# A change to a kernel

A Trainium2 kernel in Tile for eight cores. Each change is traced through the code before it is run; then its result is given, and at the end why.

## The inputs

From the reference program:

~~~python
kernel_name = 'mk_seq_preln_d1_jaxref_r8_752ed8'
~~~

The reference program's inputs, by name, type and shape, before any split over the cores:

~~~text
L0_attn_x: bfloat16 [8, 512, 128]
L0_attn_W_spec: bfloat16 [128, 128]
L0_attn_W_decay: bfloat16 [128, 64]
L0_attn_b_decay: bfloat16 [64]
L0_attn_freqs: bfloat16 [64]
L0_attn_W_out: bfloat16 [128, 128]
L0_ffn_w_q: bfloat16 [128, 2048]
L0_ffn_bn_gamma: bfloat16 [2048]
L0_ffn_bn_beta: bfloat16 [2048]
L0_ffn_keys: bfloat16 [8, 32, 2, 128]
L0_ffn_down_embed: bfloat16 [1024, 128]
L0_ffn_up_embed: bfloat16 [1024, 128]
~~~

## The kernel

This version passes the check below. Lines that stand in the diff are not repeated here, as marked.

~~~python
import math
from contextlib import ExitStack
from concourse import mybir
A = mybir.AluOpType
AF = mybir.ActivationFunctionType
AX = mybir.AxisListType
f32 = mybir.dt.float32
f16 = mybir.dt.float16
bf = mybir.dt.bfloat16
i32 = mybir.dt.int32
MAGIC = 12582912.0
def input_shard_spec():
    return {"L0_attn_x": (("core_a", "core_b", "hbm"), None, None)}
def kernel(tc, ins, outs):
    nc = tc.nc
    V, G, S, T = nc.vector, nc.gpsimd, nc.scalar, nc.tensor
    out = outs[0]
    groups = [list(range(8))]
    with tc.sbuf_pool(name="sb", bufs=1) as p, tc.sbuf_pool(name="wk", bufs=4) as wk, \
            tc.psum_pool(name="ps", bufs=1) as pp:
        def mm(name):
            return pp.tile([128, 512], f32, name=name, tag="mm", bufs=6)
        def tr(name, shape):
# ... lines 24 to 31 stand in the diff
            ld(fr[i * 64:i * 64 + 64, :], ins["L0_attn_freqs"].rearrange("(f o) -> f o", o=1))
        wsp = p.tile([128, 128], bf, name="wsp")
        ld(wsp[:], ins["L0_attn_W_spec"][:, :])
        wdc = p.tile([128, 64], bf, name="wdc")
        ld(wdc[:], ins["L0_attn_W_decay"][:, :])
        for i in range(2):
            ld(bd[i * 64:i * 64 + 64, :], ins["L0_attn_b_decay"].rearrange("(f o) -> f o", o=1))
        wq = p.tile([128, 2048], bf, name="wq")
        ld(wq[:], ins["L0_ffn_w_q"][:, :])
        wo = p.tile([128, 128], bf, name="wo")
        ld(wo[:], ins["L0_attn_W_out"][:, :])
        wos = p.tile([128, 128], bf, name="wos")
        ld(wos[0:64, :], ins["L0_attn_W_out"][64:128, :])
        ld(wos[64:128, :], ins["L0_attn_W_out"][0:64, :])
        ky = p.tile([128, 4, 128], bf, name="ky")
        ld(ky[:], ins["L0_ffn_keys"].rearrange("h k e d -> (h k e) d").rearrange("(q p) d -> p q d", p=128))
        dn = p.tile([128, 8, 128], bf, name="dn")
        ld(dn[:], ins["L0_ffn_down_embed"].rearrange("(q p) d -> p q d", p=128))
        gb = p.tile([32, 128], bf, name="gb")
        ld(gb[0:16, :], ins["L0_ffn_bn_gamma"].rearrange("(c p) -> c p", p=128))
        ld(gb[16:32, :], ins["L0_ffn_bn_beta"].rearrange("(c p) -> c p", p=128))
# ... lines 53 to 66 stand in the diff
            pid_i = p.tile([128, 128], i32, name="pid_i")
            G.iota(pid_i[:], [[1, 128]], base=0, channel_multiplier=-1)
            mhalf = p.tile([128, 2], f32, name="mhalf")
            G.memset(mhalf[:], -0.5)
            sgn = p.tile([128, 1], f32, name="sgn")
            G.memset(sgn[0:64, :], -sc2)
            G.memset(sgn[64:128, :], sc2)
            hpi = p.tile([128, 1], f32, name="hpi")
            G.memset(hpi[:], 0.5 * math.pi)
            ones_bf = p.tile([128, 1], bf, name="ones_bf")
# ... lines 77 to 143 stand in the diff
                us = mm(f"uss{c}")
                T.matmul(us[0:64, 0:256], lhsT=wsp[:, 64:128], rhs=xT1[c][:], start=True, stop=True)
                T.matmul(us[64:128, 0:256], lhsT=wsp[:, 0:64], rhs=xT1[c][:], start=True, stop=True)
                uu = mm(f"ups{c}")
                T.matmul(uu[:, 0:256], lhsT=wsp[:], rhs=xT1[c][:], start=True, stop=True)
                dd_ = mm(f"dps{c}")
                for i in range(2):
                    T.matmul(dd_[i * 64:i * 64 + 64, 0:256], lhsT=wdc[:], rhs=xT1[c][:], start=True, stop=True)
                ups.append(uu)
                uss.append(us)
                dps.append(dd_)
                th.append(p.tile([128, 256], f32, name=f"th{c}"))
# ... lines 156 to 166 stand in the diff
            y1 = [p.tile([128, 256], bf, name=f"y1{c}") for c in range(2)]
# ... lines 168 to 180 stand in the diff
                for c in range(4):
                    T.transpose(tw[:, c, :], wq[:, (b * 4 + c) * 128:(b * 4 + c) * 128 + 128], ident[:])
                S.copy(wqT[:, b * 4:b * 4 + 4, :], tw[:])
            prep_wq(0)
            prep_wq(1)
            readout(0)
            V.tensor_tensor_scan(gg[:, sl[1]], dec[1][:], m1[1][:], gg[:, 255:256], A.mult, A.add)
# ... lines 188 to 220 stand in the diff
            for k in range(4):
                T.matmul(tps[k][:], lhsT=csb[:, 0:128], rhs=wq[:, k * 512:k * 512 + 512], start=True, stop=True)
            for c in range(16):
                T.matmul(sps[:, c:c + 1], lhsT=wq[:, c * 128:c * 128 + 128], rhs=csb[:, 128:129], start=True, stop=True, skip_group_check=True)
            for k in range(4):
                ks_ = slice(k * 512, k * 512 + 512)
                if k % 2 == 1:
                    tsb = p.tile([128, 512], bf, name=f"tsb{k}")
                    S.copy(tsb[:], tps[k][:])
                    V.tensor_tensor(prod[:, ks_], tsb[:], wq[:, ks_], A.mult)
                else:
# ... lines 232 to 253 stand in the diff
            V.tensor_tensor(ms[:], mu, mu, A.mult)
            var = p.tile([128, 16], f32, name="var")
            V.tensor_tensor(var[:], tot[:, 16:32], ms[:], A.subtract)
            V.tensor_scalar(var[:], var[:], 0.0, None, A.max)
            lv = p.tile([128, 16], f32, name="lv")
# ... lines 259 to 315 stand in the diff
                m8 = wk.tile([128, 16, 8], f32, name="m8")
# ... lines 317 to 335 stand in the diff
                    V.max(v8[:, h, :], cs[:, h, :])
                src = wk.tile([128, 3, 64], f16, name="src")
                v8i = v8[:].bitcast(i32).rearrange("p a b -> p (a b)")
# ... lines 339 to 406 stand in the diff
~~~

## The check

Each version is built for the chip and then run in the instruction-level simulator with its race detector on. The run must end, and the outputs must be finite and agree with the reference within bounds. A version can fail by a data race, a semaphore race, a deadlock, NaN or inf, wrong values, a read of memory that it has not written, or a refusal by the build. The simulator fills memory that was never written with NaN and refuses most reads of bytes that still belong to an earlier tile. Tile gives a tile its slot at its first write; tiles of one tag take their slots in the order in which the code first writes them, while other ready work may be reordered; a deadlock over slots is found when the kernel is built.

## Change 1, to the kernel above

~~~diff
--- before.py
+++ after.py
@@ -24,8 +24,9 @@
             return pp.tile(shape, bf, name=name, tag="tr", bufs=2)
         def ld(dst, src):
             nc.sync.dma_start(out=dst, in_=src)
-        x_sb = p.tile([128, 4, 128], bf, name="x_sb")
-        ld(x_sb[:], ins["L0_attn_x"][0].rearrange("(t p) d -> p t d", p=128))
+        x_sb = p.tile([128, 2, 2, 128], bf, name="x_sb")
+        for c in range(2):
+            ld(x_sb[:, c, :, :], ins["L0_attn_x"][0, c * 256:c * 256 + 256, :].rearrange("(p i) d -> p i d", i=2))
         fr = p.tile([128, 1], bf, name="fr")
         bd = p.tile([128, 1], bf, name="bd")
         for i in range(2):
@@ -53,14 +54,14 @@
         up = p.tile([128, 16, 128], bf, name="up")
         for i in range(2):
             ld(up[i * 64:i * 64 + 64, :, :], ins["L0_ffn_up_embed"].rearrange("(a b) d -> a b d", b=16))
-        every = p.tile([128, 8, 32], f32, name="every")
-        mine = p.tile([128, 32], f32, name="mine")
-        eo = [p.tile([128, 8, 128], bf, name=f"eo{t}") for t in range(4)]
-        mo = [p.tile([128, 128], bf, name=f"mo{t}") for t in range(4)]
+        every = p.tile([128, 8, 33], f32, name="every")
+        mine = p.tile([128, 33], f32, name="mine")
+        eo = [p.tile([64, 8, 256], bf, name=f"eo{t}") for t in range(4)]
+        mo = [p.tile([64, 256], bf, name=f"mo{t}") for t in range(4)]
         ET = mybir.EngineType
         sc2 = 2.0 * math.pi * (1.0 - 1e-6)
-        with tc.collective(replica_groups=groups, shared_outs=[every[:]] + [e[:] for e in eo], sems=5) as cc, ExitStack() as order:
-            order.enter_context(tc.manual_schedule(engines={ET.PE, ET.Activation, ET.DVE, ET.Pool}))
+        with tc.collective(replica_groups=groups, shared_outs=[every[:]] + [e[:] for e in eo], sems=5) as cc, \
+                tc.manual_schedule(engines={ET.PE, ET.Activation, ET.DVE, ET.Pool}):
             S.preload_act_table_set("silu_and_others")
             ti = p.tile([128, 512], i32, name="ti")
             G.iota(ti[:], [[1, 512]], base=0, channel_multiplier=0)
@@ -77,67 +78,55 @@
             G.memset(ones_bf[:], 1.0)
             eps = p.tile([128, 1], f32, name="eps")
             G.memset(eps[:], 1e-5)
-            one1 = p.tile([1, 128], bf, name="one1")
-            G.memset(one1[:], 1.0)
             ident = p.tile([128, 128], bf, name="ident")
             V.tensor_scalar(ident[:], pid_i[:], 0, None, A.is_equal)
-            def ln_stats(src, name, c):
+            def ln_stats(src, name, c, on_pool):
                 st = p.tile([128, 2, 6], f32, name=name + f"st{c}")
                 mv = p.tile([128, 2, 2], f32, name=name + f"mv{c}")
                 for i in range(2):
                     V.bn_stats(st[:, i, :], src(2 * c + i))
                 for i in range(2):
                     V.bn_aggr(mv[:, i, :], st[:, i, :])
+                rs = p.tile([128, 2], f32, name=name + f"rs{c}")
                 ve = p.tile([128, 2], f32, name=name + f"ve{c}")
-                V.tensor_scalar(ve[:], mv[:, :, 1], 1e-5, None, A.add)
-                rs = p.tile([128, 2], f32, name=name + f"rs{c}")
-                G.tensor_tensor(rs[:], ve[:], mhalf[:], A.pow)
+                if on_pool:
+                    V.tensor_scalar(ve[:], mv[:, :, 1], 1e-5, None, A.add)
+                    G.tensor_tensor(rs[:], ve[:], mhalf[:], A.pow)
+                else:
+                    S.activation(ve[:], mv[:, :, 1], AF.Ln, bias=eps[:, 0:1])
+                    S.activation(rs[:], ve[:], AF.Exp, scale=-0.5)
                 return mv, rs
             def ln_apply(dst, src, mr, c):
                 for i in range(2):
                     V.tensor_scalar(dst(2 * c + i), src(2 * c + i), mr[0][:, i, 0:1], mr[1][:, i:i + 1], A.subtract, A.mult)
             def xt(t):
-                return x_sb[:, t, :]
+                return x_sb[:, t // 2, t % 2, :]
             xn1 = p.tile([128, 4, 128], bf, name="xn1")
             def xn1t(t):
                 return xn1[:, t, :]
-            l1 = [ln_stats(xt, "l1", 0)]
+            l1 = [ln_stats(xt, "l1", c, True) for c in range(2)]
             frf = p.tile([128, 1], f32, name="frf")
             V.tensor_scalar(frf[:], fr[:], 0.1, 1.0 / (2.0 * math.pi), A.mult, A.mult)
             cyc = p.tile([128, 512], f32, name="cyc")
             S.activation(cyc[:], ti[:], AF.Copy, scale=frf[:, 0:1])
-            l1.append(ln_stats(xt, "l1", 1))
+            tp1 = [tr(f"tp1{c}", [128, 2, 128]) for c in range(2)]
+            xT1 = [p.tile([128, 256], bf, name=f"xT1{c}") for c in range(2)]
+            for c in range(2):
+                ln_apply(xn1t, xt, l1[c], c)
+                for i in range(2):
+                    T.transpose(tp1[c][:, i, :], xn1[:, 2 * c + i, :], ident[:])
+                S.copy(xT1[c][:].rearrange("d (p i) -> d i p", i=2), tp1[c][:])
             rnd = p.tile([128, 512], f32, name="rnd")
             V.tensor_scalar(rnd[:], cyc[:], MAGIC, None, A.add)
             nr = p.tile([128, 512], f32, name="nr")
             V.scalar_tensor_tensor(nr[:], rnd[:], MAGIC, cyc[:], A.subtract, A.subtract)
-            Sn = p.tile([128, 512], bf, name="Sn")
-            S.activation(Sn[:], nr[:], AF.Sin, scale=sgn[:, 0:1])
-            tp1 = [tr(f"tp1{c}", [128, 2, 128]) for c in range(2)]
-            xT1 = [p.tile([128, 256], bf, name=f"xT1{c}") for c in range(2)]
-            for c in range(2):
-                ln_apply(xn1t, xt, l1[c], c)
-                for i in range(2):
-                    T.transpose(tp1[c][:, i, :], xn1[:, 2 * c + i, :], ident[:])
             ab = p.tile([128, 512], f32, name="ab")
             V.tensor_scalar(ab[:].bitcast(i32), nr[:].bitcast(i32), 0x7FFFFFFF, None, A.bitwise_and)
-            S.copy(xT1[0][:], tp1[0][:].rearrange("p a b -> p (a b)"))
-            Cc = p.tile([128, 512], bf, name="Cc")
-            S.activation(Cc[:], ab[:], AF.Sin, scale=-sc2, bias=hpi[:, 0:1])
-            V.tensor_copy(xT1[1][:], tp1[1][:].rearrange("p a b -> p (a b)"))
             bdf = p.tile([128, 1], f32, name="bdf")
             V.tensor_scalar(bdf[:], bd[:], 0.5, None, A.mult)
-            kidx = p.tile([128, 16, 32], i32, name="kidx")
-            G.iota(kidx[:], [[0, 16], [1, 32]], base=0, channel_multiplier=0)
-            io64i = p.tile([128, 64, 2], i32, name="io64i")
-            G.iota(io64i[:], [[1, 64], [0, 2]], base=0, channel_multiplier=0)
-            io64 = p.tile([128, 64, 2], f16, name="io64")
-            G.tensor_copy(io64[:], io64i[:])
-            ident16 = p.tile([128, 128], f16, name="ident16")
-            G.tensor_copy(ident16[:], ident[:])
-            xn2 = p.tile([128, 4, 129], bf, name="xn2")
-            G.memset(xn2[:, :, 128:129], 1.0)
             gg = p.tile([128, 512], bf, name="gg")
+            Sn = p.tile([128, 512], bf, name="Sn")
+            Cc = p.tile([128, 512], bf, name="Cc")
             ups, uss, dps, m1, m2, th, dec = [], [], [], [], [], [], []
             sl = [slice(0, 256), slice(256, 512)]
             for c in range(2):
@@ -156,11 +145,17 @@
                 dec.append(p.tile([128, 256], f32, name=f"dec{c}"))
                 m1.append(p.tile([128, 256], bf, name=f"m1{c}"))
                 m2.append(p.tile([128, 256], bf, name=f"m2{c}"))
+                S.activation(Sn[:, sl[c]], nr[:, sl[c]], AF.Sin, scale=sgn[:, 0:1])
+                S.activation(Cc[:, sl[c]], ab[:, sl[c]], AF.Sin, scale=-sc2, bias=hpi[:, 0:1])
                 S.activation(th[c][:], dd_[:, 0:256], AF.Tanh, scale=0.5, bias=bdf[:, 0:1])
+            S.preload_act_table_set("natural_log_exp_and_others")
             for c in range(2):
                 V.tensor_tensor(m2[c][:], uss[c][:, 0:256], Sn[:, sl[c]], A.mult)
                 V.tensor_tensor(m1[c][:], ups[c][:, 0:256], Cc[:, sl[c]], A.mult)
-                V.tensor_scalar(dec[c][:], th[c][:], 0.5, 0.5, A.mult, A.add)
+                if c == 0:
+                    V.tensor_scalar(dec[c][:], th[c][:], 0.5, 0.5, A.mult, A.add)
+                else:
+                    G.tensor_scalar(dec[c][:], th[c][:], 0.5, 0.5, A.mult, A.add)
                 V.tensor_tensor(m1[c][:], m1[c][:], m2[c][:], A.add)
                 if c == 0:
                     V.tensor_tensor_scan(gg[:, sl[0]], dec[0][:], m1[0][:], 0.0, A.mult, A.add)
@@ -168,13 +163,19 @@
             y2 = [p.tile([128, 256], bf, name=f"y2{c}") for c in range(2)]
             aps = [mm(f"aps{c}") for c in range(2)]
             def readout(c):
+                for h in range(2):
+                    for r in range(2):
+                        hh = slice(h * 64, h * 64 + 64)
+                        T.matmul(aps[c][r * 64:r * 64 + 64, h * 128:h * 128 + 128], lhsT=ident[hh, hh], rhs=x_sb[hh, c, r, :],
+                                 start=True, stop=False, skip_group_check=True)
                 V.tensor_tensor(y1[c][:], gg[:, sl[c]], Cc[:, sl[c]], A.mult)
                 V.tensor_tensor(y2[c][:], gg[:, sl[c]], Sn[:, sl[c]], A.mult)
-                for i in range(2):
-                    o = aps[c][:, i * 128:i * 128 + 128]
-                    T.matmul(o, lhsT=ident[:], rhs=x_sb[:, 2 * c + i, :], start=True, stop=False)
-                    T.matmul(o, lhsT=y1[c][:, i * 128:i * 128 + 128], rhs=wo[:], start=False, stop=False)
-                    T.matmul(o, lhsT=y2[c][:, i * 128:i * 128 + 128], rhs=wos[:], start=False, stop=True)
+                for h in range(2):
+                    for y, w in ((y1, wo), (y2, wos)):
+                        for r in range(2):
+                            T.matmul(aps[c][r * 64:r * 64 + 64, h * 128:h * 128 + 128],
+                                     lhsT=y[c][:, h * 128:h * 128 + 128].rearrange("f (s r) -> f r s", r=2)[:, r, :],
+                                     rhs=w[:], start=False, stop=(w is wos), skip_group_check=True)
             wqT = p.tile([128, 16, 128], bf, name="wqT")
             def prep_wq(b):
                 tw = tr(f"tw{b}", [128, 4, 128])
@@ -188,33 +189,46 @@
             prep_wq(2)
             readout(1)
             prep_wq(3)
+            kidx = p.tile([128, 16, 32], i32, name="kidx")
+            G.iota(kidx[:], [[0, 16], [1, 32]], base=0, channel_multiplier=0)
+            io64i = p.tile([128, 64, 2], i32, name="io64i")
+            G.iota(io64i[:], [[1, 64], [0, 2]], base=0, channel_multiplier=0)
+            io64 = p.tile([128, 64, 2], f16, name="io64")
+            G.tensor_copy(io64[:], io64i[:])
+            identr = p.tile([128, 64], f16, name="identr")
+            G.tensor_copy(identr[0:64, :], ident[0:64, 0:64])
+            G.tensor_copy(identr[64:128, 0:32], ident[64:128, 96:128])
+            G.tensor_copy(identr[64:128, 32:64], ident[64:128, 64:96])
+            xn2 = p.tile([128, 4, 129], bf, name="xn2")
+            G.memset(xn2[:, :, 128:129], 1.0)
+            one33 = p.tile([33, 128], bf, name="one33")
+            G.memset(one33[:], 1.0)
+            bhl = p.tile([33, 512], bf, name="bhl")
+            G.memset(bhl[:], 0.0)
+            gbt = p.tile([128, 32], bf, name="gbt")
+            def at(t):
+                return aps[t // 2][:, t % 2 * 128:t % 2 * 128 + 128]
+            def xn2t(t):
+                return xn2[:, t, 0:128]
+            xT2 = p.tile([128, 512], bf, name="xT2")
+            cps = mm("cps")
+            l2 = [ln_stats(at, "l2", c, False) for c in range(2)]
             kT = p.tile([128, 16, 32], bf, name="kT")
             tk = tr("tk", [128, 4, 128])
             for q in range(4):
                 T.transpose(tk[:, q, :], ky[:, q, :], ident[:])
             for e in range(2):
                 S.copy(kT[:, e * 8:e * 8 + 8, :], tk[:].rearrange("p q (h k e) -> p (q h) k e", h=2, e=2)[:, :, :, e])
-            def at(t):
-                return aps[t // 2][:, t % 2 * 128:t % 2 * 128 + 128]
-            def xn2t(t):
-                return xn2[:, t, 0:128]
-            xT2 = p.tile([128, 512], bf, name="xT2")
-            cps = mm("cps")
-            l2 = [ln_stats(at, "l2", c) for c in range(2)]
-            dT = p.tile([128, 8, 128], bf, name="dT")
-            for b in range(2):
-                td = tr(f"td{b}", [128, 4, 128])
-                for c in range(4):
-                    T.transpose(td[:, c, :], dn[:, b * 4 + c, :], ident[:])
-                S.copy(dT[:, b * 4:b * 4 + 4, :], td[:])
-            dTj = dT[:].rearrange("p q r -> p (q r)").rearrange("p (a b) -> p b a", b=16)
-            S.preload_act_table_set("natural_log_exp_and_others")
+            tg = tr("tg", [128, 32])
+            T.transpose(tg[:], gb[:], ident[0:32, 0:32])
             for c in range(2):
                 ln_apply(xn2t, at, l2[c], c)
                 for t in (2 * c, 2 * c + 1):
                     T.matmul(cps[:, 0:129], lhsT=xn2[:, t, 0:128], rhs=xn2[:, t, :], start=(t == 0), stop=(t == 3))
             csb = p.tile([128, 129], bf, name="csb")
             V.tensor_copy(csb[:], cps[:, 0:129])
+            V.tensor_scalar(mine[:, 32:33], cps[:, 128:129], 1.0 / 4096, None, A.mult)
+            V.tensor_copy(gbt[:], tg[:])
             prod = p.tile([128, 2048], bf, name="prod")
             tps = [mm(f"tps{k}") for k in range(4)]
             sps = mm("sps")
@@ -232,22 +246,30 @@
                     V.tensor_tensor(prod[:, ks_], tps[k][:], wq[:, ks_], A.mult)
                 for c in range(4 * k, 4 * k + 4):
                     T.matmul(sps[:, 16 + c:17 + c], lhsT=prod[:, c * 128:c * 128 + 128], rhs=ones_bf[:], start=True, stop=True, skip_group_check=True)
-            V.tensor_scalar(mine[:], sps[:, 0:32], 1.0 / 4096, None, A.mult)
+            V.tensor_scalar(mine[:, 0:32], sps[:, 0:32], 1.0 / 4096, None, A.mult)
             cc.remote_dma_broadcast_einops(every[:], mine[:], remote_sem=cc.sems[0], repeat="R p f -> S p R f")
             for c in range(2):
                 tp = tr(f"tp2{c}", [128, 2, 128])
                 for i in range(2):
                     T.transpose(tp[:, i, :], xn2[:, 2 * c + i, 0:128], ident[:])
                 S.copy(xT2[:, c * 256:c * 256 + 256], tp[:].rearrange("p a b -> p (a b)"))
-            gbt = p.tile([128, 32], f32, name="gbt")
-            tg = tr("tg", [128, 32])
-            T.transpose(tg[:], gb[:], ident[0:32, 0:32])
-            V.tensor_copy(gbt[:], tg[:])
+            bps = mm("bps")
+            for c in range(16):
+                T.matmul(bps[0:33, c * 32:c * 32 + 32], lhsT=gbt[:, 16 + c:17 + c].broadcast_to([128, 33]), rhs=kT[:, c, :],
+                         start=True, stop=True, skip_group_check=True)
+            bt = p.tile([33, 512], bf, name="bt")
+            S.copy(bt[:], bps[0:33, :])
+            S.copy(bhl[0:1, :], bps[0:1, :])
+            V.tensor_tensor(bhl[32:33, :], bps[32:33, :], bt[32:33, :], A.subtract)
             x1 = p.tile([128, 4, 128], f32, name="x1")
-            for c in range(2):
-                V.tensor_copy(x1[:, 2 * c:2 * c + 2, :].rearrange("p a b -> p (a b)"), aps[c][:, 0:256])
+            S.copy(x1[:, 0:2, :].rearrange("p a b -> p (a b)"), aps[0][:, 0:256])
+            sims = []
+            for t in range(4):
+                sim = mm(f"sim{t}")
+                T.matmul(sim[:], lhsT=one33[:], rhs=bhl[:], start=True, stop=False, skip_group_check=True)
+                sims.append(sim)
             cc.wait_inc(cc.sems[0], 16, acquire=[every[:]])
-            tot = p.tile([128, 32], f32, name="tot")
+            tot = p.tile([128, 33], f32, name="tot")
             V.tensor_reduce(tot[:], every[:].rearrange("p r f -> p f r"), AX.X, A.add)
             mu = tot[:, 0:16]
             ms = p.tile([128, 16], f32, name="ms")
@@ -259,57 +281,48 @@
             S.activation(lv[:], var[:], AF.Ln, bias=eps[:, 0:1])
             rstd = p.tile([128, 16], f32, name="rstd")
             S.activation(rstd[:], lv[:], AF.Exp, scale=-0.5)
+            xTc = p.tile([128, 512], bf, name="xTc")
+            V.tensor_scalar(xTc[:], xT2[:], tot[:, 32:33], None, A.subtract)
             scl = p.tile([128, 16], f32, name="scl")
             V.tensor_tensor(scl[:], rstd[:], gbt[:, 0:16], A.mult)
             ks = [p.tile([128, 8, 32], bf, name=f"ks{i}") for i in range(2)]
+            Msb = [p.tile([128, 256], bf, name=f"Msb{i}") for i in range(2)]
             for i in range(2):
                 V.tensor_tensor(ks[i][:], kT[:, i * 8:i * 8 + 8, :], scl[:, i * 8:i * 8 + 8].unsqueeze(2).broadcast_to([128, 8, 32]), A.mult)
-            msc = p.tile([128, 16], f32, name="msc")
-            G.tensor_tensor(msc[:], mu, scl[:], A.mult)
-            sh = p.tile([128, 16], bf, name="sh")
-            G.tensor_tensor(sh[:], gbt[:, 16:32], msc[:], A.subtract)
-            Msb = [p.tile([128, 256], bf, name=f"Msb{i}") for i in range(2)]
             for i in range(2):
-                mps = mm(f"mps{i}")
+                mps = pp.tile([128, 512], f32, name=f"mps{i}", tag="tr", bufs=2)
                 for c in range(8):
                     T.matmul(mps[:, c * 32:c * 32 + 32], lhsT=wqT[:, i * 8 + c, :], rhs=ks[i][:, c, :], start=True, stop=True, skip_group_check=True)
                 if i == 0:
                     S.copy(Msb[i][:], mps[:, 0:256])
                 else:
                     V.tensor_copy(Msb[i][:], mps[:, 0:256])
-            bps = mm("bps")
-            for c in range(16):
-                T.matmul(bps[0:1, c * 32:c * 32 + 32], lhsT=sh[:, c:c + 1], rhs=kT[:, c, :], start=True, stop=True, skip_group_check=True)
-            bhi = p.tile([1, 512], bf, name="bhi")
-            S.copy(bhi[:], bps[0:1, :])
-            blo = p.tile([1, 512], bf, name="blo")
-            V.tensor_tensor(blo[:], bps[0:1, :], bhi[:], A.subtract)
-            last_front = S.preload_act_table_set("gelu_apprx_tanh_and_others")
-            order.close()
-            sims = []
             for t in range(4):
-                sim = mm(f"sim{t}")
-                xt = xT2[:, t * 128:t * 128 + 128]
-                for i in range(2):
-                    o = sim[:, i * 256:i * 256 + 256]
-                    T.matmul(o, lhsT=xt, rhs=Msb[i][:], start=True, stop=False, skip_group_check=True)
-                    T.matmul(o, lhsT=one1[:], rhs=bhi[:, i * 256:i * 256 + 256], start=False, stop=False, skip_group_check=True)
-                    T.matmul(o, lhsT=one1[:], rhs=blo[:, i * 256:i * 256 + 256], start=False, stop=True, skip_group_check=True)
-                sims.append(sim)
+                for i in range(2):
+                    T.matmul(sims[t][:, i * 256:i * 256 + 256], lhsT=xTc[:, t * 128:t * 128 + 128], rhs=Msb[i][:], start=False, stop=True, skip_group_check=True)
+            dT = p.tile([128, 8, 128], bf, name="dT")
+            dTj = dT[:].rearrange("p q r -> p (q r)").rearrange("p (a b) -> p b a", b=16)
             Gt = p.tile([128, 16, 256], bf, name="Gt")
-            last_gelu = None
-            for b in range(8):
-                gps = mm(f"gps{b}")
-                for jj in range(2):
-                    for r in range(2):
-                        T.matmul(gps[r * 64:r * 64 + 64, jj * 256:jj * 256 + 256].rearrange("p (t s) -> p t s", t=4),
-                                 lhsT=dTj[:, b * 2 + jj, :], rhs=xT2[:].rearrange("p (t r s) -> p r t s", t=4, r=2)[:, r, :, :],
-                                 start=True, stop=True, skip_group_check=True)
-                with tc.issue_after(last_front.ins):
-                    last_gelu = S.activation(Gt[:, b * 2:b * 2 + 2, :].rearrange("p a b -> p (a b)"), gps[:], AF.Gelu_apprx_tanh)
-            with tc.issue_after(last_gelu.ins):
+            def gelus():
+                for b in range(2):
+                    td = tr(f"td{b}", [128, 4, 128])
+                    for c in range(4):
+                        T.transpose(td[:, c, :], dn[:, b * 4 + c, :], ident[:])
+                    S.copy(dT[:, b * 4:b * 4 + 4, :], td[:])
+                S.preload_act_table_set("gelu_apprx_tanh_and_others")
+                for b in range(8):
+                    gps = pp.tile([128, 512], f32, name=f"gps{b}", tag="tr", bufs=2)
+                    for jj in range(2):
+                        for r in range(2):
+                            T.matmul(gps[r * 64:r * 64 + 64, jj * 256:jj * 256 + 256].rearrange("p (t s) -> p t s", t=4),
+                                     lhsT=dTj[:, b * 2 + jj, :], rhs=xT2[:].rearrange("p (t r s) -> p r t s", t=4, r=2)[:, r, :, :],
+                                     start=True, stop=True, skip_group_check=True)
+                    S.activation(Gt[:, b * 2:b * 2 + 2, :].rearrange("p a b -> p (a b)"), gps[:], AF.Gelu_apprx_tanh)
                 S.preload_act_table_set("exp_and_others")
-            def topk(t):
+                S.copy(x1[:, 2:4, :].rearrange("p a b -> p (a b)"), aps[1][:, 0:256])
+            st = [dict() for _ in range(4)]
+            def keys(t):
+                d = st[t]
                 pk = wk.tile([128, 512], f32, name="pk")
                 V.scalar_tensor_tensor(pk[:].bitcast(i32), sims[t][:].bitcast(i32), -32,
                                        kidx[:].rearrange("p a b -> p (a b)"), A.bitwise_and, A.bitwise_or)
@@ -317,19 +330,25 @@
                 for c in range(16):
                     V.max(m8[:, c, :], pk[:, c * 32:c * 32 + 32])
                 m8i = m8[:].bitcast(i32)
-                X, Y = m8[:, 0:8, :], m8[:, 8:16, :]
                 xi = wk.tile([128, 8, 8], i32, name="xi")
                 V.tensor_scalar(xi[:], m8i[:, 0:8, :], 31, 5, A.bitwise_and, A.logical_shift_left)
                 yi = wk.tile([128, 8, 8], i32, name="yi")
                 V.tensor_scalar(yi[:], m8i[:, 8:16, :], 31, None, A.bitwise_and)
                 cs = wk.tile([128, 8, 24], f32, name="cs")
                 ci = wk.tile([128, 8, 24], i32, name="ci")
-                for dst, a, b in ((cs, X, Y), (ci, xi[:], yi[:])):
+                d.update(m8=m8, xi=xi, yi=yi, cs=cs, ci=ci)
+            def cands(t):
+                d = st[t]
+                X, Y = d["m8"][:, 0:8, :], d["m8"][:, 8:16, :]
+                for dst, a, b in ((d["cs"], X, Y), (d["ci"], d["xi"][:], d["yi"][:])):
                     G.tensor_tensor(dst[:, :, 0:8], a[:, :, 0:1].broadcast_to([128, 8, 8]), b, A.add)
                     G.tensor_tensor(dst[:, :, 8:20].rearrange("p h (a b) -> p h a b", a=3),
                                     a[:, :, 1:4].unsqueeze(3).broadcast_to([128, 8, 3, 4]),
                                     b[:, :, 0:4].unsqueeze(2).broadcast_to([128, 8, 3, 4]), A.add)
                     G.tensor_tensor(dst[:, :, 20:24], a[:, :, 4:8], b[:, :, 0:1].broadcast_to([128, 8, 4]), A.add)
+            def best(t):
+                d = st[t]
+                cs, ci = d["cs"], d["ci"]
                 V.scalar_tensor_tensor(cs[:].bitcast(i32), cs[:].bitcast(i32), -1024, ci[:], A.bitwise_and, A.bitwise_or)
                 v8 = wk.tile([128, 8, 8], f32, name="v8")
                 for h in range(8):
@@ -339,68 +358,119 @@
                 ei = wk.tile([128, 2, 64], i32, name="ei")
                 V.tensor_scalar(ei[:, 0, :], v8i, 4, 63, A.logical_shift_right, A.bitwise_and)
                 V.tensor_scalar(ei[:, 1, :], v8i, 15, None, A.bitwise_and)
-                G.tensor_copy(src[:, 0:2, :], ei[:])
                 dd = wk.tile([128, 8, 8], f32, name="dd")
                 G.tensor_tensor(dd[:], v8[:], v8[:, :, 0:1].broadcast_to([128, 8, 8]), A.subtract)
+                G.tensor_copy(src[:, 0:2, :], ei[:])
                 ee = wk.tile([128, 8, 8], f32, name="ee")
                 S.activation(ee[:], dd[:], AF.Exp)
+                d.update(src=src, ee=ee)
+            def weights(t):
+                d = st[t]
+                src, ee = d["src"], d["ee"]
                 zz = wk.tile([128, 8], f32, name="zz")
                 V.tensor_reduce(zz[:], ee[:], AX.X, A.add)
                 rz = wk.tile([128, 8], f32, name="rz")
                 V.reciprocal(rz[:], zz[:])
                 G.tensor_tensor(src[:, 2, :].rearrange("p (a b) -> p a b", a=8), ee[:], rz[:].unsqueeze(2).broadcast_to([128, 8, 8]), A.mult)
-                trp = pp.tile([128, 3, 64], f16, name="trp", tag="tr", bufs=2)
+                trp = pp.tile([128, 3, 64], f32, name="trp", tag="tr", bufs=2)
                 for k in range(3):
                     for r in range(2):
                         rr = slice(r * 64, r * 64 + 64)
-                        T.transpose(trp[rr, k, :], src[rr, k, :], ident16[rr, rr])
+                        T.matmul(trp[rr, k, :], lhsT=src[rr, k, :], rhs=identr[rr, :], start=True, stop=True, skip_group_check=True)
                 kk = wk.tile([128, 3, 64], f16, name="kk")
                 S.copy(kk[:], trp[:])
-                return kk
-            def onehot(kk):
-                Aw = wk.tile([128, 32, 64, 2], f16, name="Aw")
-                Bw = wk.tile([128, 32, 16, 2], f16, name="Bw")
+                d.update(kk=kk, Aw=wk.tile([128, 32, 64, 2], f16, name="Aw", bufs=2), Bw=wk.tile([128, 32, 16, 2], f16, name="Bw", bufs=2))
+            def onehot(t, hf):
+                d = st[t]
+                h = slice(hf * 16, hf * 16 + 16)
+                Aw, Bw = d["Aw"], d["Bw"]
                 io_a = io64[:].unsqueeze(1)
                 def bc(k, n):
-                    return kk[:, k, :].rearrange("p (s o) -> p s o", o=2).unsqueeze(2).broadcast_to([128, 32, n, 2])
-                V.tensor_tensor(Bw[:], bc(1, 16), io_a[:, :, 0:16, :].broadcast_to([128, 32, 16, 2]), A.is_equal)
-                G.tensor_tensor(Bw[:], Bw[:], bc(2, 16), A.mult)
-                V.tensor_tensor(Aw[:], bc(0, 64), io_a.broadcast_to([128, 32, 64, 2]), A.is_equal)
-                return Aw, Bw
-            def experts(t, Aw, Bw):
-                W = [mm(f"W{t}{b}") for b in range(2)]
-                Wv = [w[:].rearrange("p (j s) -> p j s", j=16) for w in W]
-                for ph in range(2):
-                    for s in range(32):
-                        for r in range(2):
-                            b = ph ^ r
-                            slot = b * 32 + s
-                            rr = slice(r * 64, r * 64 + 64)
-                            T.matmul(Wv[b][rr, :, s], lhsT=Aw[rr, slot // 2, :, slot % 2],
-                                     rhs=Bw[rr, slot // 2, :, slot % 2], start=True, stop=True, skip_group_check=True)
-                Vt = wk.tile([128, 16, 64], bf, name="Vt")
-                for b in range(2):
-                    ws = wk.tile([128, 16, 32], bf, name="ws")
-                    S.copy(ws[:], Wv[b])
-                    V.tensor_tensor(Vt[:, :, b * 32:b * 32 + 32], ws[:], Gt[:, :, t * 64 + b * 32:t * 64 + b * 32 + 32], A.mult)
-                ops = mm(f"ops{t}")
+                    return d["kk"][:, k, :].rearrange("p (s o) -> p s o", o=2)[:, h, :].unsqueeze(2).broadcast_to([128, 16, n, 2])
+                V.tensor_tensor(Bw[:, h], bc(1, 16), io_a[:, :, 0:16, :].broadcast_to([128, 16, 16, 2]), A.is_equal)
+                G.tensor_tensor(Bw[:, h], Bw[:, h], bc(2, 16), A.mult)
+                V.tensor_tensor(Aw[:, h], bc(0, 64), io_a.broadcast_to([128, 16, 64, 2]), A.is_equal)
+            def scatter(t, hf):
+                d = st[t]
+                if hf == 0:
+                    d["W"] = [mm(f"W{t}{b}") for b in range(2)]
+                for s in range(32):
+                    f = hf * 32 + s
+                    for r in range(2):
+                        rr = slice(r * 64, r * 64 + 64)
+                        T.matmul(d["W"][hf ^ r][:].rearrange("p (j s) -> p j s", j=16)[rr, :, s], lhsT=d["Aw"][rr, f // 2, :, f % 2],
+                                 rhs=d["Bw"][rr, f // 2, :, f % 2], start=True, stop=True, skip_group_check=True)
+            def evac(t):
+                d = st[t]
+                d["Vt"] = wk.tile([128, 16, 64], bf, name="Vt", bufs=2)
+                d["ws"] = [wk.tile([128, 16, 32], bf, name=f"ws{b}", bufs=2) for b in range(2)]
+                for b in range(2 if t < 3 else 1):
+                    S.copy(d["ws"][b][:], d["W"][b][:].rearrange("p (j s) -> p j s", j=16))
+            def value(t):
+                d = st[t]
+                for b in (1, 0):
+                    src = d["ws"][b][:] if t < 3 or b == 0 else d["W"][b][:].rearrange("p (j s) -> p j s", j=16)
+                    V.tensor_tensor(d["Vt"][:, :, b * 32:b * 32 + 32], src, Gt[:, :, t * 64 + b * 32:t * 64 + b * 32 + 32], A.mult)
+            def final(t):
+                d = st[t]
+                d["ops"] = mm(f"ops{t}")
                 for j in range(16):
                     for r in range(2):
                         rr = slice(r * 64, r * 64 + 64)
-                        T.matmul(ops[rr, 0:128], lhsT=Vt[rr, j, :], rhs=up[rr, j, :], start=(j == 0), stop=(j == 15), skip_group_check=True)
-                V.tensor_tensor(mo[t][:], ops[:, 0:128], x1[:, t, :], A.add)
+                        T.matmul(d["ops"][rr, 0:128], lhsT=d["Vt"][rr, j, :], rhs=up[rr, j, :], start=(j == 0), stop=(j == 15), skip_group_check=True)
+            def send(t):
+                for r in range(2):
+                    rr = slice(r * 64, r * 64 + 64)
+                    V.tensor_tensor(mo[t][:, r * 128:r * 128 + 128], st[t]["ops"][rr, 0:128], x1[rr, t, :], A.add)
                 cc.remote_dma_broadcast_einops(eo[t][:], mo[t][:], remote_sem=cc.sems[1 + t], repeat="R p f -> S p R f")
                 cc.wait_inc(cc.sems[1 + t], 16, acquire=[eo[t][:]])
-                nc.sync.dma_start(out=out[:, t * 128:t * 128 + 128, :].rearrange("r p d -> p r d"), in_=eo[t][:])
-            kk0 = topk(0)
-            kk1 = topk(1)
-            oh0 = onehot(kk0)
-            kk2 = topk(2)
-            experts(0, *oh0)
-            oh1 = onehot(kk1)
-            kk3 = topk(3)
-            experts(1, *oh1)
-            oh2 = onehot(kk2)
-            experts(2, *oh2)
-            oh3 = onehot(kk3)
-            experts(3, *oh3)
+                nc.sync.dma_start(out=out[:, t * 128:t * 128 + 128, :].rearrange("R (s r) d -> s R (r d)", r=2), in_=eo[t][:])
+            gelus()
+            keys(0)
+            cands(0)
+            keys(1)
+            cands(1)
+            best(0)
+            keys(2)
+            weights(0)
+            cands(2)
+            best(1)
+            onehot(0, 0)
+            scatter(0, 0)
+            weights(1)
+            onehot(0, 1)
+            scatter(0, 1)
+            keys(3)
+            evac(0)
+            best(2)
+            cands(3)
+            onehot(1, 0)
+            scatter(1, 0)
+            weights(2)
+            onehot(1, 1)
+            scatter(1, 1)
+            value(0)
+            final(0)
+            best(3)
+            evac(1)
+            onehot(2, 0)
+            scatter(2, 0)
+            weights(3)
+            onehot(2, 1)
+            scatter(2, 1)
+            send(0)
+            value(1)
+            final(1)
+            evac(2)
+            onehot(3, 0)
+            scatter(3, 0)
+            onehot(3, 1)
+            scatter(3, 1)
+            send(1)
+            value(2)
+            final(2)
+            evac(3)
+            send(2)
+            value(3)
+            final(3)
+            send(3)
~~~

### Trace

1. The hunks in order.
 - `x_sb` becomes [128, 2, 2, 128], loaded by two DMAs with token c·256+2p+i.
 - `every` and `mine` widen to 33 columns. `eo` and `mo` become 64 partitions × 256. The manual schedule now covers the whole body.
 - `ln_stats` gains a ScalarE branch, and `xT1` is copied through a `(p i)` view.
 - `Sn` and `Cc` are computed per half, and `dec[1]` moves to GpSimd.
 - `readout` writes `aps[c]` in 64-partition pieces: four residual matmuls first, then the y matmuls.
 - Constants move; `identr`, `one33`, `bhl` and a bf16 `gbt` are new; `tg` moves earlier.
 - `bps` gets 33 rows, the `sim` tiles are opened before the remote wait, and `xTc` is new.
 - `mps` and `gps` move to tag "tr".
 - The top-k stage is split into functions, `trp` becomes fp32, and `Aw`/`Bw`/`Vt`/`ws` get bufs=2.
 - The output DMA gets a new layout.

2. Is token order kept? Tile (c,i), row p, holds token c·256+2p+i. `S.copy(xT1[c][:].rearrange("d (p i) -> d i p", i=2), tp1[c][:])` puts it in column 2p+i, so the scan runs sequentially. In `readout`, x row h·64+s with i=r is token c·256+h·128+2s+r. The y view `"f (s r) -> f r s"` picks column h·128+2s+r, the same token, and the output lands on row r·64+s. `send` places row r·64+s in `mo[t][s, r*128:...]`, and `"R (s r) d -> s R (r d)"` writes token 2s+r of block t. The mapping agrees end to end.

3. Does the residual survive in `aps[c]`? The tile is `mm`, [128, 512] fp32, exactly one 2 KiB bank. The order on TensorE for c=0 is:
 - (h=0,r=0): start=True, partitions 0–63, columns 0–127, from x rows 0–63.
 - (h=0,r=1): start=True, partitions 64–127, columns 0–127.
 - (h=1,r=0): start=True, partitions 0–63, columns 128–255, from x rows 64–127.
 - (h=1,r=1): start=True, partitions 64–127, columns 128–255.
 - Only then, for h=0, `y1` r=0 and r=1, `y2` r=0 and r=1, all `start=False`; then the same for h=1.

4. The Trainium skill's PSUM page states that a first matmul clears the written-bits over the whole 2 KiB bank on each quadrant it writes, whichever columns it names, and leaves the data in place. The third matmul above therefore clears the bits of columns 0–127 on partitions 0–63, and the fourth does so on 64–127. After the four, only columns 128–255 have their bits set.

5. The first later write to h=0 is `y1` with `start=False`. Its bits are clear, so it overwrites x with y1·wo and sets the bits. `y2` then accumulates on that. For h=1 the bits are still set: `y1` and `y2` of h=0 have no start flag and clear nothing, so h=1 adds correctly. At the end `at(0)` and `at(2)` hold the attention output without x, while `at(1)` and `at(3)` are right.

6. Could something restore it? The removed loop finished each column block (start, y1, y2) before the next block's start, so a later clear hit a finished sum. The new loops interleave the groups, and `skip_group_check=True` on every one of these matmuls asks for the grouping not to be checked. TensorE matmuls complete in program order, and the manual schedule lists PE, so no reordering rescues the sequence. `x1` is copied from `aps`, so the loss goes straight to the output through `x1[rr, t, :]`, and through `l2` into the normalisation. Tokens 0–127 and 256–383 of each core lose x. The numbers stay finite: the overwritten region is fully written, and the variance is that of the attention output.

7. A second hazard in the same lines: (h=0,r=0) reads rows 0–63 and (h=1,r=0) rows 64–127, and both write the same quadrants of one bank. The skill's PSUM page reports a collision for writes from different row tiles into one bank × quadrant, and Tile gives two TensorE instructions queue order only. One (h=0,r=1) matmul stands between them. Whether they overlap depends on timing, so this is possible rather than certain. In `final`, row tile r always writes quadrants of r, so that code is not exposed this way.

8. Do the pre-opened `sims` lose bits too? `one33` with `start=True` writes all 512 columns of a bank of its own, then two `start=False` matmuls add to disjoint halves. No second start enters that bank, so these accumulate.

9. Is the bias complete? `bps[0:33]` carries beta·k on every row. `bhl` is zeroed by `G.memset(bhl[:], 0.0)`, then row 0 gets the bf16 value and row 32 the remainder via `bt[32:33, :]`. The mean term moved into `xTc`: `mine[:, 32:33]` is the token sum over 4096, and summing eight ranks gives the mean per feature. Both columns ranges of `mine` are written before the broadcast.

10. Slots. "mm" has 6: before `sps`, aps0, aps1 and tps0–3 are live; `sps` takes tps0's slot after `prod` k=0, which does not need `sps`. Four sims plus aps1 make 5; W00 takes the sixth, and W01 takes sim0's after `keys(0)` or aps1's after the S copy in `gelus`. No cycle appears. "tr" has 2: mps0 is freed by ScalarE, mps1 by VectorE, then td and gps alternate, each drained by an earlier ScalarE instruction. `evac(3)` leaves W31 for VectorE, which reads it in `value(3)`; its slot is not needed afterwards.

11. Operands. GpSimd's new `dec[1]` reads `th[1]`, in SBUF. `trp` is a real matmul into fp32; `identr[64:128]` swaps the two 32-blocks from ident columns 96–127 and 64–95, giving rows 64–95 (diagonal at column 32+) and 96–127 (column 0+). Thus source rows 64–95 of `src`... the output column index m pairs with row k where identr[k,m]=1: row 64 has its one at column 32.

12. Correction to the reading of step 11's last point: `rhs=identr` with `lhsT=src` gives out[i, m] = src[k(m), i], so slots on r=1 are permuted by 32: m=0 takes row 96. `scatter` with hf puts f in bank `hf ^ r`, so for r=1, f=0–31 (rows 96–127) go to bank 1, column block 32–63. The swap and the XOR cancel, so this part is right.

13. Weighing: step 5 is certain on every schedule and needs no collision check; step 7 depends on overlap and on a detector seeing it. The forecast is finite outputs that miss the residual for half of the tokens, beyond any reasonable bound.

Verdict before the run: it gives wrong values (chance of passing: 4 in 100).

### Result

The version failed with a data race.

~~~text
concourse.bass_interp.WorkerRaceCondition: Worker process crashed during simulation: 1 (exit code 1), 2 (exit code 1), 3 (exit code 1), 4 (exit code 1), 5 (exit code 1), 6 (exit code 1), 7 (exit code 1), 8 (exit code 1)
Worker 1 raised bass_rust.PsumBankConflict: PSUM bank conflict (core 0): PE WRITE(aps0_260) and the earlier PE WRITE(aps0_260) both use PSUM bank 2, partitions 0-31, and nothing orders them: the earlier instruction is PE instruction #46 and engine PE is only synchronized with PE instructions through #12. PSUM collision: two Tensor Engine matmuls from different row tiles (stationary operands at SBUF partitions 0 and 64, tiling mode 64x64) write the same PSUM bank quadrant (partitions 0-63 and 0-63) without ordering. The PE array runs different row tiles of one tiling mode concurrently; on trn2  [cut]
Prior Instruction I-275 :  PE Matmult wait:S[DVE_88]>=21 out=[dt.float32@aps0_260_set:[[512, 64], [1, 128]]] in=[dt.bfloat16@x_sb_103_set:[[512, 64], [1, 128]], dt.bfloat16@ident_164_set:[[128, 64], [1, 64]]] start_tensor_calc=True stop_tensor_calc=False tile_size=(64, 64) tile_position=(0, 0) ldweights=False  layer=timed_kernel
Current Instruction I-277 :  PE Matmult out=[dt.float32@aps0_260_set+128:[[512, 64], [1, 128]]] in=[dt.bfloat16@x_sb_103_set+32768:[[512, 64], [1, 128]], dt.bfloat16@ident_164_set+8256:[[128, 64], [1, 64]]] start_tensor_calc=True stop_tensor_calc=False tile_size=(64, 64) tile_position=(64, 0) ldweights=False  layer=timed_kernel
Prior Instruction Traceback:
File "kernel.py", line 187, in kernel
readout(0)
File "kernel.py", line 169, in readout
T.matmul(aps[c][r * 64:r * 64 + 64, h * 128:h * 128 + 128], lhsT=ident[hh, hh], rhs=x_sb[hh, c, r, :],
~~~

## Trying a fix

Step 7 found this fault: I-275 and I-277, from `ident` rows 0-63 and 64-127, write one `aps0_260` quadrant unordered. Step 5's lost residual sits in the same lines. A repair can use one row tile per quadrant and finish each column block before the next block's start.

~~~diff
--- before.py
+++ after.py
@@ -164,12 +164,10 @@
             aps = [mm(f"aps{c}") for c in range(2)]
             def readout(c):
-                for h in range(2):
-                    for r in range(2):
-                        hh = slice(h * 64, h * 64 + 64)
-                        T.matmul(aps[c][r * 64:r * 64 + 64, h * 128:h * 128 + 128], lhsT=ident[hh, hh], rhs=x_sb[hh, c, r, :],
-                                 start=True, stop=False, skip_group_check=True)
                 V.tensor_tensor(y1[c][:], gg[:, sl[c]], Cc[:, sl[c]], A.mult)
                 V.tensor_tensor(y2[c][:], gg[:, sl[c]], Sn[:, sl[c]], A.mult)
                 for h in range(2):
+                    for r in range(2):
+                        T.matmul(aps[c][r * 64:r * 64 + 64, h * 128:h * 128 + 128], lhsT=ident[:, h * 64:h * 64 + 64], rhs=x_sb[:, c, r, :],
+                                 start=True, stop=False, skip_group_check=True)
                     for y, w in ((y1, wo), (y2, wos)):
                         for r in range(2):
~~~

All matmuls into `aps` now contract over 128 partitions, so no two row tiles meet in a quadrant. The identity columns h·64 to h·64+63 pick the same tokens as before. The h=1 starts clear bits only after the h=0 sums are complete. No tile or slot is added. The PSUM count stays at eight banks. The remaining risk is a second fault in the large rewrite, in the slots, the sends or the reordered top-k stage, which the early stop hid. Chance of passing: 82 in 100.

The patched version passed the check.

The run confirms that the patched kernel passes; it was not run on a chip. The full contraction cures the race. "one `aps0_260` quadrant" is too narrow: both write partitions 0–63, two quadrants. The finishing order is not a need: hoisted h=1 residuals with `start=False` would, by the skill's rule, overwrite cleared columns; no run tested that. The patch gives up issuing the h=1 residuals before the `y1` and `y2` matmuls of h=0.

## Why change 1 failed

The deciding rule stands in the message and on the Trainium skill's PSUM page: row tiles of one tiling mode run concurrently and may not write one bank × quadrant unordered. Disjoint columns do not help. Before the change, `lhsT=ident[:]` contracted all 128 rows, and each column block was finished before the next one started.

A chip can be harmed too: the page measured error 1004 for two writes from different row tiles into one bank × quadrant at four or more fp32 columns per matmul, and here there are 128.

The trace in hindsight. Step 7 found the very pair, then wrote "this is possible rather than certain" and weighed it by timing. It assumed that the checker needs an actual overlap, and that the intervening matmul matters. The test is whether anything orders the two writes. Step 13 then ranked wrong values first, although an unordered write stops the run inside `readout(0)`, long before outputs are compared. Step 6's program-order completion serves its point about the written-bits, but it does not make writes from different row tiles safe.

Steps 4 and 5 stand by the skill's zero-region rule. That second fault never showed in a run of its own, since the race stopped the first one. The patched version lacks it, because its loop over `h` finishes the h=0 sums before the h=1 starts.

Step 10 leaves `cps` out of its count; `tps3` needs its slot, after `csb` and `mine` have read it.

To carry over. When a matmul is cut to fewer than 128 contraction rows, list for each output bank and quadrant the start partitions of the stationary operands. Two different row tiles of one tiling mode there with no wait or explicit drain between them are a race, whatever columns they write and whatever their queue order.
